# A change to a kernel

A Trainium2 kernel in raw Bass. Each change is traced through the code before it is run; then its result is given, and at the end why.

## The inputs

From the reference program:

~~~python
kernel_name = 'mk_decoder_postln_d1_seqx_r4_7d43ac'
~~~

The reference program's inputs, by name, type and shape:

~~~text
x: float32 [32, 256, 256]
ctx_1024: float32 [32, 256, 256]
mask_BxSxS2_bf0: bool [32, 256, 256]
L0_attn_lmlg: float32 [256]
L0_attn_theta: float32 [256]
L0_attn_last_conv_init: float32 [256]
L0_xattn_Wq: float32 [256, 256]
L0_xattn_bq: float32 [256]
L0_xattn_Wk: float32 [256, 256]
L0_xattn_bk: float32 [256]
L0_xattn_Wv: float32 [256, 256]
L0_xattn_bv: float32 [256]
L0_xattn_ln_g: float32 [256]
L0_xattn_ln_b: float32 [256]
L0_ffn_scale: float32 [256]
L0_ffn_centroids: float32 [8, 256]
L0_ffn_up_w: float32 [8, 256, 1024]
L0_ffn_down_w: float32 [8, 512, 256]
~~~

## The kernel

This version passes the check below. Parts that the changes do not touch are left out, as marked.

~~~python
import numpy as np
import concourse.bass as bass
from concourse import mybir
from contextlib import ExitStack
F32 = mybir.dt.float32
F32R = mybir.dt.float32r
BF16 = mybir.dt.bfloat16
U32 = mybir.dt.uint32
I32 = mybir.dt.int32
ALU = mybir.AluOpType
ACT = mybir.ActivationFunctionType
AX = mybir.AxisListType
P = 128
SEQ, TOK, C = 32, 256, 256
# ... lines 15 to 19 left out
E, HID = 8, 512
# ... lines 21 to 24 left out
CAP = SEQ * TOK + P
PAD = E * CAP
NTILES = SEQ * TOK // P + E - 1
# ... lines 28 to 34 left out
HI_AT = {(SEQ - 3, 14): (0,), (SEQ - 2, 4): (1,), (SEQ - 2, 8): (4,), (SEQ - 1, 1): (2,), (SEQ - 1, 6): (3,)}
LO_AT = {(SEQ - 2, 3): (0,), (SEQ - 2, 10): (1,), (SEQ - 1, 3): (4,), (SEQ - 1, 8): (2,), (SEQ - 1, 13): (3,)}
# ... lines 37 to 47 left out
class Item:
    def __init__(self, i, k):
        self.i, self.k = i, k
        self.runtime = not isinstance(i, int)
    def __add__(self, d):
        return Item(self.i, self.k + d)
    def __sub__(self, d):
        return Item(self.i, self.k - d)
    def mod(self, m):
        return self.k % m
    def times(self, c, j=0):
        return self.i * (UNROLL * c) + (self.k * c + j) if self.runtime else self.k * c + j
    def uses(self, m):
        return self.i * (UNROLL // m) + (self.k // m + 1) if self.runtime else self.k // m + 1
    def edge(self):
        return not 5 <= self.k < SEQ - 3
    def within(self, lo, hi):
        return self.runtime or lo <= self.k < hi
def build(nc, x, ctx_in, lmlg, theta, last_conv, Wq, bq, Wk, bk, Wv, bv, ln_g, ln_b, ffn_scale, centroids, up_w, down_w, out):
    stack = ExitStack()
    with stack:
        def sb(name, shape, dt=F32):
            return stack.enter_context(nc.sbuf_tensor(name, shape, dt))
        def bank(name, scope=stack):
            return scope.enter_context(nc.psum_tensor(name, [P, 512], F32))
        def sem(name):
            return stack.enter_context(nc.semaphore(name))
        q_dram = nc.dram_tensor("q_pieces", (2, NCH, 2, P, TOK), F32)
        k_dram = nc.dram_tensor("k_pieces", (2, NCH, 2, P, TOK), F32)
        m_dram = nc.dram_tensor("neg_max", (2, 2, HPC, TOK), F32)
        buckets = nc.dram_tensor("buckets", (PAD + P, ROWW), F32)
        up_sb = sb("up_sb", [P, E * UPW], F32R)
        ident = sb("ident", [P, P])
        scale_bc = sb("scale_bc", [P, C])
        neg_half = sb("neg_half", [P, 1])
        filled = sb("filled", [P, E])
        pad_row = sb("pad_row", [P, ROWW])
        tile_row = sb("tile_row", [1, NTILES], I32)
        tile_up = sb("tile_up", [1, NTILES], I32)
        tile_dn = sb("tile_dn", [1, NTILES], I32)
        tail_row = sb("tail_row", [1, E], I32)
        base = sb("base", [1, E])
        tno = sb("tno", [1, NTILES])
        scan = sb("scan", [1, 2, 2 * E])
        first = sb("first", [1, 3, E + 1])
        first_end, first_no, first_rows = first[:, 0], first[:, 1], first[:, 2]
        phase1 = ExitStack()
        def sb1(name, shape, dt=F32):
            return phase1.enter_context(nc.sbuf_tensor(name, shape, dt))
        state = sb1("state", [P, 2, NTC, C])
        by_re = sb1("by_re", [P, 2, NTC, C])
        xt = sb1("xt", [P, 2, NTC, C])
        ct = sb1("ct", [P, 2, NTC, C])
        x1T = sb1("x1T", [P, NCH, TOK])
        ctT = sb1("ctT", [P, NCH, TOK])
        q32 = sb1("q32", [P, NCH, TOK])
        k32 = sb1("k32", [P, NCH, TOK])
        q_hi = sb1("q_hi", [P, NCH, TOK], F32R)
        q_lo = sb1("q_lo", [P, NCH, TOK], F32R)
        k_hi = sb1("k_hi", [P, NCH, TOK], F32R)
        k_lo = sb1("k_lo", [P, NCH, TOK], F32R)
        wq_sb = sb1("wq_sb", [P, NCH, C])
        wk_sb = sb1("wk_sb", [P, NCH, C])
        wv_sb = sb1("wv_sb", [P, NCH, C])
        u = sb1("u", [P, NTC, C])
        VW = DH + 1
        probs = sb1("probs", [P, 8, NTC, TOK])
        v_aug = sb1("v_aug", [P, 4, NTC, H * VW + 32 - VW])
        q_st = sb1("q_st", [P, H, TOK], F32R)
        k_st = sb1("k_st", [P, H, TOK], F32R)
        x1 = sb1("x1", [P, 4, NTC, C])
        qn = sb1("qn", [P, 4, NTC, C])
        oT = sb1("oT", [P, H // 4, TOK])
        o = sb1("o", [P, NTC, C])
        oq = sb1("oq", [P, NTC, C])
        y1, y2 = o, oq
        xnT = sb1("xnT", [P, NCH, TOK])
        xw = sb1("xw", [P, NTC, C])
        junk = sb1("junk", [P, C], BF16)
        bq_sb = sb1("bq_sb", [P, NCH])
        bk_sb = sb1("bk_sb", [P, NCH])
        bv_cut = sb1("bv_cut", [P, NTC * C], BF16)
        scale_col = sb1("scale_col", [P, NCH])
        g_bc = sb1("g_bc", [P, C])
        b_bc = sb1("b_bc", [P, C])
        decay = sb1("decay", [P, 2, C])
        decay_im2, decay_re = decay[:, 0], decay[:, 1]
        centT = sb1("centT", [P, NCH, E])
        cent_sq = sb1("cent_sq", [P, NCH, E])
# ... lines 137 to 139 left out
        before = sb1("before", [P, P], BF16)
# ... lines 141 to 169 left out
        ids = sb1("ids", [P, SEQ, NTC], I32)
        S_ps = [bank("S0", phase1), bank("S1", phase1)]
        T_ps = [bank("T0", phase1), bank("T1", phase1)]
        O_ps = bank("O", phase1)
        M_ps = [bank(n, phase1) for n in ("M0", "M1", "M2")]
# ... lines 175 to 180 left out
        names2 = """dn0 dn1 table_pool early table tails up_hi lo_dve tile0 tile1 tile2 tile3 xs_ok xsT_pe xsT_hi xsT_lo
            g_pe a_pe gate_ok gated_ok gT_pe gT_ok y_pe y2_ok ln3 rstd3 res_ok token_ok sent0 sent1 pool_waits sp_waits dve_waits"""
        z = {n: sem("z_" + n) for n in names2.split()}
        names = """angles_in past_in params fill setup_pool setup_dve setup_act setup_pe pads ups ident_ok
            x_in0 x_in1 ctx_in0 ctx_in1 conv u_ok ln1 rstd1 x1_ok x1T_pe x1T_ok ctT_pe ctT_ok
            q_pe q_ok k_pe k_ok q_cut k_cut v_pe v_ok q_out0 q_out1 k_out0 k_out1 stack0 stack1 s_pe max_ok
            negT neg_ok neg_out neg_in0 neg_in1 t_pe exp_ok pv o_ev x_pe o_ok qn_pe qn_ok oq_ok lnx rstdx
# ... lines 188 to 192 left out
        def wait(eng, name, item, per=1, j=None):
            if not item.runtime and item.k >= SEQ:
                item, j = Item(0, SEQ - 1), per
            wait_value(eng, name, item.times(per, per if j is None else j))
# ... lines 197 to 204 left out
        def wait_ring(eng, sm, item, ring, per):
            if not item.runtime:
                while item.k >= SEQ:
# ... lines 208 to 212 left out
        def steps(eng, body, end=SEQ):
            for n in range(-2, end):
                body(Item(0, n))
        def active(item):
            return item.within(0, SEQ)
# ... lines 218 to 221 left out
        def experts():
# ... lines 223 to 227 left out
            gate = sb2("gate", [P, HID])
# ... lines 229 to 240 left out
            row_f = sb2("row_f", [1, 2, NTILES])
            eno_f = sb2("eno_f", [1, NTILES])
            past_e = sb2("past_early", [1, EARLY, E])
            picked_e = sb2("picked_early", [1, EARLY, E])
            st3 = sb2("st3", [P, 6])
            mv3 = sb2("mv3", [P, 2])
            rs3 = sb2("rs3", [P, 2])
            token = sb2("token", [P, 2], U32)
            XT_ps, A_ps, G_ps, GT_ps, Y_ps = (bank(n) for n in ("XT", "A", "G", "GT", "Y"))
            tile_in = [z[f"tile{r}"] for r in range(RING)]
            dn_in = [z["dn0"], z["dn1"]]
            dn_v = down_w.rearrange("e (o p) n -> p (e o) n", p=P)
            sent = [z["sent0"], z["sent1"]]
            out_rows = out.rearrange("n t d -> (n t) d")
            def const_wait(eng):
                if eng.engine in (mybir.EngineType.Pool, mybir.EngineType.SP):
                    eng.sem_inc(z["pool_waits" if eng.engine == mybir.EngineType.Pool else "sp_waits"], 1)
            def wait_value(eng, name, v):
                sm = z[name] if isinstance(name, str) else name
                if isinstance(v, int):
                    if v > 0:
                        eng.wait_ge(sm, v)
                else:
                    eng.wait_ge(sm, v)
                    const_wait(eng)
            def wait(eng, name, item, per=1, j=None):
                wait_value(eng, name, item.times(per, per if j is None else j))
            def wait_ring(eng, sm, item, ring, per):
                wait_value(eng, sm, item.uses(ring) * per)
            def steps(eng, body):
                loops = (NTILES - 2 - LEAD) // UNROLL
                for n in range(-2, LEAD):
                    body(Item(0, n))
                with eng.Fori(0, loops) as i:
                    for k in range(UNROLL):
                        body(Item(i, LEAD + k))
                for n in range(LEAD + UNROLL * loops, NTILES + 2):
                    body(Item(0, n))
            def is_step(t, k):
                return not t.runtime and t.k == k
            def active(item):
                return item.within(0, NTILES)
# ... lines 283 to 289 stand in the diff
                    wait(sp, "y_pe", d - 2)
                    r = sp.value_load(tile_dn[0:1, bass.ds(d.times(1), 1)], min_val=0, max_val=(E - 1) * HCH)
                    sp.dma_start(dn_sb[:, d.mod(2)].rearrange("p (o n) -> p o n", o=HCH), dn_v[:, bass.ds(r, HCH), :]).then_inc(dn_in[d.mod(2)], 16)
                def step(t):
                    n, d = t + 2, t - 1
                    if active(d) and (d.runtime or d.k >= 2):
                        load_down(d)
                    if is_step(n, EARLY):
                        sp.wait_ge(s["pads"], 16)
                        for p in range(2):
                            sp.wait_ge(scat[p], 16 * NTC * SEQ // 2)
                        sp.wait_ge(z["tails"], 16 * E)
                        sp.wait_ge(z["table"], TABLE)
                    if active(n):
                        if n.runtime or n.k >= RING:
                            wait(sp, "token_ok", n - RING)
                        r = sp.value_load(tile_row[0:1, bass.ds(n.times(1), 1)], min_val=0, max_val=PAD)
                        sp.dma_start(xr[:, n.mod(RING), :], buckets[bass.ds(r, P), :]).then_inc(tile_in[n.mod(RING)], 16)
# ... lines 308 to 317 stand in the diff
                    sp.wait_ge(scat[p], 16 * NTC * ((SEQ - 2 - p) // 2))
                steps(sp, step)
                for p in range(2):
                    sp.wait_ge(sent[p], 16 * ((NTILES + 1 - p) // 2))
            def gpsimd(pool, between):
                g = nc.gpsimd
                def step(t):
                    m, f = t - 1, t - 2
                    if active(f):
                        wait(pool, "res_ok", f)
                        wait(pool, "token_ok", f)
                        g.indirect_dma_start(out=out_rows, out_offset=bass.IndirectOffsetOnAxis(ap=token[:, f.mod(2):f.mod(2) + 1], axis=0),
                                             in_=res[:, f.mod(2), :], in_offset=None, bounds_check=SEQ * TOK - 1,
                                             oob_is_err=False).then_inc(sent[f.mod(2)], 16)
                    if active(m):
                        wait(pool, "ln3", m, 2)
                        g.tensor_scalar(rs3[:, 0:1], mv3[:, 1:2], LN_EPS, None, ALU.add).then_inc(z["rstd3"], 1)
                        wait(pool, "rstd3", m, 2, 1)
                        g.tensor_tensor(rs3[:, 1:2], rs3[:, 0:1], neg_half[:, :], ALU.pow).then_inc(z["rstd3"], 1)
                    between(t)
# ... lines 338 to 344 stand in the diff
                        wait(act, "gT_pe", m)
                        wait(act, "y_pe", m - 2)
                        a_.activation(gT[:, m.mod(2)], GT_ps[:, :], ACT.Copy).then_inc(z["gT_ok"], 1)
                    if active(t):
                        wait(act, "g_pe", t)
                        wait(act, "gated_ok", m)
                        a_.activation(gate[:, :], G_ps[:, :], ACT.Silu).then_inc(z["gate_ok"], 1)
                    if active(n):
# ... lines 353 to 358 stand in the diff
                t_ = nc.tensor
                def up(ps, xT, off):
                    terms = [(w, src, c) for c in range(NCH) for w, src in ((0, up_hi), (0, up_sb), (1, up_hi))]
                    for k, (w, src, c) in enumerate(terms):
                        last = t_.matmul(ps[:, :], xT[:, w, c * P:(c + 1) * P], src[:, bass.ds(off + c * 2 * HID, HID)],
                                         start=(k == 0), stop=(k == len(terms) - 1))
                    return last
                def step(t):
                    m, n = t - 1, t + 1
                    if active(m):
                        wait(pe, "gated_ok", m)
                        wait(pe, "gT_ok", m - 1)
                        for c in range(HCH):
                            last = t_.transpose(GT_ps[:, c * P:(c + 1) * P], gated[:, c * P:(c + 1) * P], ident[:, :])
                        last.then_inc(z["gT_pe"], 1)
                    if is_step(t, 0):
                        pe.wait_ge(z["early"], EARLY_TABLE)
                        pe.wait_ge(z["up_hi"], E)
                        pe.wait_ge(z["lo_dve"], E)
                    if is_step(t, EARLY):
                        pe.wait_ge(z["table"], TABLE)
                    if active(t):
                        off = pe.value_load(tile_up[0:1, bass.ds(t.times(1), 1)], min_val=0, max_val=(E - 1) * UPW)
                        wait(pe, "xsT_lo", t)
                        wait(pe, "gate_ok", m)
                        up(G_ps, xsT[:, t.mod(2)], off + HID).then_inc(z["g_pe"], 1)
                    if active(n):
                        wait(pe, "xs_ok", n)
                        wait(pe, "xsT_lo", t)
                        for c in range(NCH):
                            last = t_.transpose(XT_ps[:, c * P:(c + 1) * P], xs[:, c * P:(c + 1) * P], ident[:, :])
                        last.then_inc(z["xsT_pe"], 1)
                    if active(t):
                        wait(pe, "gated_ok", m)
                        up(A_ps, xsT[:, t.mod(2)], off).then_inc(z["a_pe"], 1)
                    if active(m):
                        wait_ring(pe, dn_in[m.mod(2)], m, 2, 16)
                        wait(pe, "gT_ok", m)
                        wait(pe, "y2_ok", m - 1)
                        for c in range(HCH):
                            last = t_.matmul(Y_ps[:, 0:C], gT[:, m.mod(2), c * P:(c + 1) * P], dn_sb[:, m.mod(2), c * C:(c + 1) * C],
                                             start=(c == 0), stop=(c == HCH - 1))
# ... lines 401 to 403 left out
            def early_table(dve):
# ... lines 405 to 412 left out
                wait_full = Item(0, SEQ - 4)
# ... lines 414 to 434 left out
            def vector(dve, between):
# ... lines 436 to 443 left out
                def table(part):
                    if part == 0:
# ... lines 446 to 455 left out
                    if part == 1:
# ... lines 457 to 461 left out
                    if part == 2:
# ... lines 463 to 470 left out
                def step(t):
# ... lines 472 to 480 left out
                    if active(t):
# ... lines 482 to 484 left out
                        v.tensor_tensor(gated[:, :], A_ps[:, :], gate[:, :], ALU.mult).then_inc(z["gated_ok"], 1)
# ... lines 486 to 505 left out
            return sync, gpsimd, scalar, tensor, vector, early_table, is_step
        sync2, gpsimd2, scalar2, tensor2, vector2, early_table, is_step = experts()
        last3 = [Item(0, SEQ - 3), Item(0, SEQ - 2), Item(0, SEQ - 1)]
        with nc.Block() as block:
            @block.sync
            def _(sp):
# ... lines 512 to 583 left out
                def step(t):
                    nxt, kv = t + 1, t + 2
# ... lines 586 to 589 left out
                    if t.k == -2:
                        write_keys(kv)
# ... lines 592 to 601 left out
                    if t.k > -2:
                        write_keys(kv)
# ... lines 604 to 609 left out
                steps(sp, step, SEQ + 1)
                sync2(sp)
            @block.gpsimd
            def _(pool):
                g = nc.gpsimd
                g.memset(ones_bf[:, :], 1.0).then_inc(s["setup_pool"], 1)
                g.memset(ident[:, :], 0.0).then_inc(s["ident_ok"], 1)
                pool.wait_ge(s["ident_ok"], 1)
                g.affine_select(out=ident[:, :], in_=ident[:, :], compare_op=ALU.not_equal, fill=1.0, base=0,
                                pattern=[[-1, P]], channel_multiplier=1).then_inc(s["ident_ok"], 1)
                g.memset(state[:, 1], 0.0).then_inc(s["setup_pool"], 1)
                g.memset(neg_half[:, :], -0.5).then_inc(s["setup_pool"], 1)
# ... lines 622 to 624 left out
                g.iota(ids[:, :, :], pattern=[[TOK, SEQ], [P, NTC]], base=0, channel_multiplier=1).then_inc(s["setup_pool"], 1)
# ... lines 626 to 674 left out
                def rstd(item, ready, per, mv, rs, done):
# ... lines 676 to 680 left out
                    g.tensor_tensor(rs[:, 1], rs[:, 0], neg_half[:, :].to_broadcast([P, NTC]), ALU.pow).then_inc(s[done], 1)
                def rms(item):
# ... lines 683 to 693 left out
                    g.tensor_tensor(row[:, p, :, C], ms2[:, 2], neg_half[:, :].to_broadcast([P, NTC]), ALU.pow).then_inc(s["rms"], 1)
# ... lines 695 to 701 left out
                def scatter(item):
                    if not active(item):
                        return
                    p = item.mod(2)
                    wait(pool, "slot_ok", item, SLOT)
                    wait(pool, "id_ok", item)
                    wait(pool, "rms", item, 4)
                    for c in range(NTC):
                        g.indirect_dma_start(out=buckets[:, :], out_offset=bass.IndirectOffsetOnAxis(ap=slot[:, p, c:c + 1], axis=0),
                                             in_=row[:, p, c, :], in_offset=None, bounds_check=PAD - 1,
                                             oob_is_err=False).then_inc(scat[p], 16)
# ... lines 713 to 722 left out
                    wait(pool, ready, item, 4)
                    wait_ring(pool, out[(item - 1).mod(2)], item - 1, 2, 32)
                    g.tensor_tensor(lo[:, :, :], src, hi[:, :, :].bitcast(F32), ALU.subtract).then_inc(s[done], 1)
                def add_bias(a):
                    if not active(a):
                        return
                    wait(pool, "x1_ok", a, 2)
                    wait(pool, "x1T_pe", a)
                    g.tensor_tensor(x1[:, a.mod(4)], x1[:, a.mod(4)], b_bc[:, :].unsqueeze(1).to_broadcast([P, NTC, C]),
                                    ALU.add).then_inc(s["x1b_ok"], 1)
                def root_x(a):
                    rstd(a, "lnx", 4, mvx, rsx, "rstdx")
                def root_2(a):
                    rstd(a, "ln2", 4, mv2, rs2, "rstd2")
                def step(t):
                    n, a, b = t + 1, t - 2, t - 3
                    first = t.k < 0
                    if first:
                        rstd(t + 2, "ln1", 4, mv1, rs1, "rstd1")
                    conv_products(t + 3)
                    weigh(b)
                    add_bias(a)
                    if n.k > 0:
                        cut(n, q32[:, :, :], q_hi, q_lo, "q_ok", "q_cut", q_out)
                    offset(b)
                    conv_real(t + 3)
                    if not first:
                        rstd(t + 2, "ln1", 4, mv1, rs1, "rstd1")
                    conv_imag(t + 3, 0)
                    if n.k + 1 > 0:
                        cut(n + 1, k32[:, :, :], k_hi, k_lo, "k_ok", "k_cut", k_out)
                    conv_imag(t + 3, 1)
                    root_x(a)
                    scatter(b)
                    conv_input(t + 3)
                    root_2(a)
                    rms(a)
                def between(t):
                    i, j, k = last3
                    if is_step(t, -2):
                        weigh(i)
# ... lines 764 to 772 stand in the diff
                    if is_step(t, 0):
                        root_2(k)
                        rms(k)
                        offset(j)
                    if is_step(t, 1):
                        weigh(k)
                    if is_step(t, 2):
                        scatter(j)
                        offset(k)
                    if is_step(t, 4):
                        scatter(k)
                steps(pool, step)
                gpsimd2(pool, between)
            @block.scalar
            def _(act):
                a_ = nc.scalar
                act.wait_ge(s["setup_pool"], 1)
                a_.activation(v_aug[:, :, :, :].rearrange("p r k w -> p (r k w)"),
                              ones_bf[:, 0:1].to_broadcast([P, 4 * NTC * (H * VW + 32 - VW)]), ACT.Copy).then_inc(s["fill"], 1)
                act.wait_ge(s["angles_in"], 2 * 16)
                a_.activation(lm_t, lm_t, ACT.Exp).then_inc(s["setup_act"], 1)
                act.wait_ge(s["setup_act"], 1)
                a_.activation(decay_re, lm_t, ACT.Exp, scale=-1.0).then_inc(s["setup_act"], 1)
                act.wait_ge(s["setup_dve"], 8)
                a_.activation(trig[:, 0], angle, ACT.Sin).then_inc(s["setup_act"], 1)
                a_.activation(trig[:, 1], angle2, ACT.Sin).then_inc(s["setup_act"], 1)
                a_.activation(k_st[:, :, :].rearrange("p h t -> p (h t)"),
                              ones_bf[:, 0:1].to_broadcast([P, H * TOK]), ACT.Copy).then_inc(s["fill"], 1)
                def neg_round(item, half, b):
                    wait(act, "negT", item, 2, half + 1)
                    wait_value(act, "neg_out", item.times(32, 16 * half))
                    a_.activation(nm_row[:, :], M_ps[b][0:HPC, 0:TOK], ACT.Copy).then_inc(s["neg_ok"], 1)
                def upper(e):
                    if e == 0:
                        act.wait_ge(s["ups"], 16 * E)
                        act.wait_ge(s["u_ok"], SEQ)
                        act.wait_ge(s["conv"], 5 * SEQ)
                    if e == 1:
                        act.wait_ge(s["ctT_pe"], SEQ)
                    if e == 2:
                        act.wait_ge(s["q_pe"], 2 * SEQ)
                        act.wait_ge(s["v_pe"], 2 * SEQ)
                        act.wait_ge(s["qn_pe"], SEQ)
                        act.wait_ge(s["q_cut"], SEQ)
                        act.wait_ge(s["k_cut"], SEQ)
                    if e == 3:
                        for p in range(2):
                            act.wait_ge(q_out[p], 32 * SEQ // 2)
                            act.wait_ge(k_out[p], 32 * SEQ // 2)
                    if e == 4:
                        act.wait_ge(s["x1_ok"], 2 * SEQ)
                    if e == 5:
                        act.wait_ge(s["pv"], 4 * SEQ - 1)
                    if e == 6:
                        act.wait_ge(s["pv"], 4 * SEQ)
                    at = slice(e * UPW, (e + 1) * UPW)
                    a_.activation(up_hi[:, at], up_sb[:, at].bitcast(F32), ACT.Copy).then_inc(z["up_hi"], 1)
                def copy_sums(item, pair):
# ... lines 831 to 833 left out
                    a_.activation(oT[:, 2 * pair:2 * pair + 2, :].rearrange("p g t -> p (g t)"), O_ps[:, :], ACT.Copy).then_inc(s["o_ev"], 1)
                def copy_context(item):
# ... lines 836 to 839 left out
                    a_.activation(ctT[:, :, :].rearrange("p o t -> p (o t)"), M_ps[0][:, :], ACT.Copy).then_inc(s["ctT_ok"], 1)
                def copy_values(item):
# ... lines 842 to 845 left out
                    a_.activation(v_aug[:, item.mod(4), :, 0:H * VW].rearrange("p k (h w) -> p k h w", w=VW)[:, :, :, 0:DH],
                                  M_ps[1][:, :].rearrange("p (k h w) -> p k h w", k=NTC, w=DH), ACT.Relu).then_inc(s["v_ok"], 1)
                def exponentials(prv, h):
# ... lines 849 to 854 left out
                    a_.activation(probs[:, h % 8].rearrange("p k t -> p (k t)"), T_ps[h % 2][:, :], ACT.Exp,
                                  scale=DH ** -0.5).then_inc(s["exp_ok"], 1)
                def copy_rows(b, at):
# ... lines 858 to 861 left out
                    a_.activation(xnT[:, :, :].rearrange("p o t -> p (o t)"), M_ps[at][:, :], ACT.Copy).then_inc(s["xnT_ok"], 1)
                def squares(b):
# ... lines 864 to 868 left out
                    for c in range(NTC):
                        if c:
                            wait(act, "nx_ok", b, 2, 1)
                        a_.activation(junk[:, :], xw[:, c], ACT.Square, scale=row[:, b.mod(2), c, C:C + 1],
# ... lines 873 to 892 left out
                def between(t):
                    i, j, k = last3
                    if is_step(t, 0):
                        copy_rows(j, 2)
                        squares(j)
                    if is_step(t, 2):
                        squares(k)
                        copy_rows(k, 0)
                def step(t):
                    prv, n, kv, a, b = t - 1, t + 1, t + 2, t - 2, t - 3
                    for h in range(H):
# ... lines 904 to 906 left out
                        if h == 0 and t.k == -2:
                            copy_context(kv)
                        if h == 0:
                            if active(n):
                                wait(act, "x1T_pe", n)
                                wait(act, "q_pe", n - 1, 2)
                                a_.activation(x1T[:, :, :].rearrange("p o t -> p (o t)"), M_ps[0][:, :], ACT.Copy).then_inc(s["x1T_ok"], 1)
                        if h == 14 and active(n):
                            wait(act, "qn_pe", n)
                            wait(act, "oq_ok", n - 4, 2)
                            a_.activation(qn[:, n.mod(4)].rearrange("p c d -> p (c d)"), M_ps[2][:, :], ACT.Copy).then_inc(s["qn_ok"], 1)
                        if h == 15 and t.k != -2:
                            copy_context(kv + 1)
                        if h == 4 and t.k == -1:
                            copy_values(kv - 1)
                            copy_context(kv)
# ... lines 923 to 928 left out
                        if h == 3:
                            if active(n):
# ... lines 931 to 933 left out
                                for dst in (q_hi, q32):
                                    for c in range(NCH):
                                        a_.activation(dst[:, c], M_ps[0][:, c * TOK:(c + 1) * TOK], ACT.Relu,
                                                      bias=bq_sb[:, c:c + 1]).then_inc(s["q_ok"], 1)
                        if h == 7 and active(kv):
                            wait(act, "k_pe", kv, 2)
                            wait(act, "k_cut", kv - 1)
                            wait_ring(act, k_out[(kv - 1).mod(2)], kv - 1, 2, 32)
                            for dst in (k_hi, k32):
                                for c in range(NCH):
                                    a_.activation(dst[:, c], M_ps[1][:, c * TOK:(c + 1) * TOK], ACT.Relu,
# ... lines 945 to 947 left out
                        if h == 13 and t.k != -2:
                            copy_values(kv)
# ... lines 950 to 959 left out
            def _(pe):
                t_ = nc.tensor
                pe.wait_ge(s["ident_ok"], 2)
                def centroid_flip():
                    wait(pe, "qn_ok", Item(0, 0))
                    for c in range(NCH):
                        last = t_.transpose(M_ps[2][:, c * E:(c + 1) * E], cent[:, c * P:(c + 1) * P], ident[0:E, 0:E])
                    last.then_inc(s["setup_pe"], 1)
                def centroid_norms():
                    pe.wait_ge(s["setup_dve"], CENT_SQ)
                    for c in range(NCH):
                        last = t_.matmul(M_ps[2][:, 64:64 + E], ones_r[:, :].bitcast(F32), cent_sq[:, c, :], start=(c == 0), stop=(c == NCH - 1))
                    last.then_inc(s["setup_pe"], 1)
                def flip(dst, src):
                    for oc in range(NCH):
                        for tc in range(NTC):
                            last = t_.transpose(dst[:, oc * TOK + tc * P:oc * TOK + (tc + 1) * P], src[:, tc, oc * P:(oc + 1) * P], ident[:, :])
                    return last
                def neg_flip(item, half, b):
                    wait(pe, "max_ok", item, H, HPC * (half + 1))
                    for c in range(NTC):
                        last = t_.transpose(M_ps[b][0:HPC, c * P:(c + 1) * P], neg_max[:, item.mod(2), c, half * HPC:(half + 1) * HPC], ident[:, :])
                    last.then_inc(s["negT"], 1)
                def weighted_sum(item, grp):
                    wait(pe, "exp_ok", item, H, 4 * grp + 4)
                    if grp == 0:
                        wait(pe, "v_ok", item)
                    wait_value(pe, "o_ev", item.times(2, grp // 2))
                    for kc in range(NTC):
                        for j in range(4):
                            h = 4 * grp + j
                            last = t_.matmul(O_ps[32 * j:32 * j + 32, (grp % 2) * TOK:(grp % 2 + 1) * TOK],
# ... lines 992 to 994 left out
                def project(dst, w, xT, oc):
                    for ic in range(NCH):
                        last = t_.matmul(dst[:, oc * TOK:(oc + 1) * TOK], w[:, ic, oc * P:(oc + 1) * P], xT[:, ic, :],
                                         start=(ic == 0), stop=(ic == NCH - 1))
                    return last
                def values(item, c):
# ... lines 1001 to 1003 left out
                    if (item - 2).edge():
                        wait(pe, "o_ok", item - 4, 4, 2)
                    if c == 0:
                        if item.k == 0:
                            pe.wait_ge(s["setup_dve"], BIAS)
                        t_.matmul(M_ps[1][:, :], ones_bf[:, :], bv_cut[:, :], start=True, stop=False)
                    for ic in range(NCH):
                        last = t_.matmul(M_ps[1][:, c * C:(c + 1) * C], ctT[:, ic, c * P:(c + 1) * P], wv_sb[:, ic, :],
                                         start=False, stop=(c == NTC - 1 and ic == NCH - 1))
                    last.then_inc(s["v_pe"], 1)
                def flip_context(item):
# ... lines 1015 to 1018 left out
                    if (item - 3).edge():
                        wait(pe, "q_ok", item - 2, 4)
                        wait(pe, "o_ok", item - 5, 4)
                    flip(M_ps[0], ct[:, item.mod(2)]).then_inc(s["ctT_pe"], 1)
                def scores(cur, h):
                    if not active(cur):
                        return
                    if h % HPC == 0:
                        wait(pe, stack_in[h // HPC], cur, 64)
                    wait_value(pe, "max_ok", cur.times(H, h - 1))
                    base = 64 * cur.mod(2)
                    for c in range(NTC):
                        last = t_.matmul(S_ps[h % 2][:, c * TOK:(c + 1) * TOK], q_st[base:base + STACK, h, c * P:(c + 1) * P],
                                         k_st[base:base + STACK, h, :], start=True, stop=True)
                    last.then_inc(s["s_pe"], 1)
                def transposed_scores(prv, h):
                    if not active(prv):
                        return
                    if h % HPC == 0:
                        wait(pe, neg_in[h // HPC], prv, 16)
                    wait_value(pe, "exp_ok", prv.times(H, h - 1))
                    base = 64 * prv.mod(2)
                    for c in range(NTC):
                        last = t_.matmul(T_ps[h % 2][:, c * TOK:(c + 1) * TOK], k_st[base:base + AUG, h, c * P:(c + 1) * P],
                                         q_st[base:base + AUG, h, :], start=True, stop=True)
                    last.then_inc(s["t_pe"], 1)
                def flip_sums(a, c):
                    for g4 in range(H // 4):
                        last = t_.transpose(M_ps[1 - c][:, g4 * P:(g4 + 1) * P], oT[:, g4, c * P:(c + 1) * P], ident[:, :])
                    last.then_inc(s["x_pe"], 1)
                def distances(b):
                    wait(pe, "xnT_ok", b)
                    for c in range(NTC):
                        for oc in range(NCH):
                            last = t_.matmul(M_ps[2][:, c * E:(c + 1) * E], xnT[:, oc, c * P:(c + 1) * P], centT[:, oc, :],
                                             start=(oc == 0), stop=(oc == NCH - 1))
                    last.then_inc(s["dist_pe"], 1)
                def ranks(b):
                    wait(pe, "pick", b, PICK)
                    r0, r1, tot = 64, 64 + E, 64 + 2 * E
                    t_.matmul(M_ps[2][:, r0:r0 + E], before[:, :], onehot_bf[:, 0, :], start=True, stop=True)
                    t_.matmul(M_ps[2][:, r1:r1 + E], before[:, :], onehot_bf[:, 1, :], start=True, stop=False)
                    t_.matmul(M_ps[2][:, r1:r1 + E], ones_bf[:, :], onehot_bf[:, 0, :], start=False, stop=True)
                    t_.matmul(M_ps[2][:, tot:tot + E], ones_bf[:, :], onehot_bf[:, 0, :], start=True, stop=False)
                    t_.matmul(M_ps[2][:, tot:tot + E], ones_bf[:, :], onehot_bf[:, 1, :], start=False, stop=True)\
                        .then_inc(s["rank_pe"], 1)
# ... lines 1065 to 1081 stand in the diff
                    wait(pe, "v_ok", k)
                    wait(pe, "o_ok", i, 4)
                    wait(pe, "neg_ok", k, 2, 1)
                    for c in range(NTC):
                        flip_sums(j, c)
                    weighted_sum(k, 1)
# ... lines 1088 to 1098 stand in the diff
                    wait(pe, "o_ev", k, 2)
                    wait(pe, "o_ok", j, 4)
                    for c in range(NTC):
# ... lines 1102 to 1107 stand in the diff
                    if is_step(t, 1):
                        distances(j)
                    if is_step(t, 2):
                        ranks(j)
                        wait(pe, "o_ok", k, 4)
                        flip_rows(k, 0)
                    if is_step(t, 3):
                        wait(pe, "slot_ok", j, SLOT)
                        distances(k)
                    if is_step(t, 4):
                        ranks(k)
# ... lines 1119 to 1124 stand in the diff
                                transposed_scores(prv, head)
                        if h == 0 and t.k == -2:
                            flip_context(kv)
                        if h == 0 and active(n):
                            wait(pe, "x1_ok", n, 2)
                            wait(pe, "ctT_ok", kv if t.k > -1 else Item(0, 0))
                            flip(M_ps[0], x1[:, n.mod(4)]).then_inc(s["x1T_pe"], 1)
                        if h == 1:
                            if active(prv):
                                wait(pe, "qn_ok", t)
                                neg_flip(prv, 1, 2)
                            if active(a):
                                weighted_sum(a, 3)
                        if h == 2 and kv.k == 0:
                            pe.wait_ge(s["params"], PARAMS * 16)
                            pe.wait_ge(s["setup_pool"], 12)
                        if h == 3 and cur.k == 0:
                            centroid_flip()
                        if h == 9 and cur.k == 0:
                            centroid_norms()
                        if h in (2, 3) and active(n):
                            wait(pe, "x1T_ok", n)
                            project(M_ps[0], wq_sb, x1T, h - 2).then_inc(s["q_pe"], 1)
                        if h == 3 and active(b):
                            wait(pe, "x2_ok", b, 2)
                            wait(pe, "neg_ok", prv, 2)
                            if t.edge():
                                wait(pe, "slot_ok", b - 1, SLOT)
                            flip(M_ps[2], row[:, b.mod(2)]).then_inc(s["xnT_pe"], 1)
                        if h in (4, 5) and active(a):
                            c = h - 4
                            wait(pe, "o_ev", a, 2)
                            if c == 0:
                                wait(pe, "v_ok", n)
                                if t.edge():
                                    wait(pe, "k_ok", n, 4)
                                    wait(pe, "o_ok", b, 4, 2)
                            else:
                                wait(pe, "q_ok", n, 4)
                                if t.edge():
                                    wait(pe, "ctT_ok", kv)
                                    wait(pe, "neg_ok", prv, 2, 1)
# ... lines 1167 to 1171 left out
                        if h == 4 and t.k == -1:
                            for half in range(NTC):
                                values(kv - 1, half)
                            wait(pe, "q_ok", n, 4)
                            flip_context(kv)
                        if h in (6, 7) and active(kv):
                            wait(pe, "ctT_ok", kv)
                            wait(pe, "o_ok", a, 4, 2)
                            wait(pe, "v_ok", kv - 1)
                            project(M_ps[1], wk_sb, ctT, h - 6).then_inc(s["k_pe"], 1)
# ... lines 1182 to 1186 left out
                        if h == 9:
                            if active(cur):
                                wait(pe, "o_ok", a, 4)
                                if t.edge():
                                    wait(pe, "q_ok", n, 4)
                                    wait(pe, "ctT_ok", kv)
                                neg_flip(cur, 0, 0)
                        if h in (11, 12) and t.k != -2:
                            values(kv, h - 11)
                        if h == 14 and active(n):
# ... lines 1197 to 1203 left out
                            for c in range(NTC):
                                for oc in range(NCH):
                                    last = t_.transpose(M_ps[2][:, c * C + oc * P:c * C + (oc + 1) * P],
                                                        q32[:, oc, c * P:(c + 1) * P], ident[:, :])
# ... lines 1208 to 1210 left out
                        if h == 15 and t.k != -2:
                            flip_context(kv + 1)
# ... lines 1213 to 1216 left out
            def _(dve):
# ... lines 1218 to 1261 left out
                def centroids_scaled():
                    dve.wait_ge(s["setup_pe"], 1)
                    ctv = centT[:, :, :].rearrange("p o e -> p (o e)")
                    setup(v.tensor_scalar(ctv, M_ps[2][:, 0:NCH * E], -2.0, None, ALU.mult))
# ... lines 1266 to 1269 left out
                def centroids_squared():
                    dve.wait_ge(s["setup_pe"], 2)
                    setup(v.tensor_copy(cent_norm[:, :], M_ps[2][:, 64:64 + E]))
# ... lines 1273 to 1287 left out
                def maxima(cur, h):
# ... lines 1289 to 1293 left out
                    v.tensor_reduce(neg_max[:, cur.mod(2), :, h], S_ps[h % 2][:, :].rearrange("p (c t) -> p c t", c=NTC),
# ... lines 1295 to 1431 left out
                def between(t, table):
                    i, j, k = last3
                    if is_step(t, -2):
                        lower(6)
                    if is_step(t, -1):
# ... lines 1437 to 1439 left out
                    if is_step(t, 0):
# ... lines 1441 to 1443 left out
                    if is_step(t, 1):
# ... lines 1445 to 1447 left out
                    if is_step(t, 2):
                        for n in range(4):
                            slots(j, n)
                    if is_step(t, 3):
                        for n in range(PICK):
                            pick(k, n)
                    if is_step(t, 4):
# ... lines 1455 to 1457 left out
                    if is_step(t, 5):
                        table(1)
                    if is_step(t, 6):
                        table(2)
                def divide(a, c, stage):
                    src = M_ps[1 - c][:, :].rearrange("p (h w) -> p h w", w=32)
                    if stage == 0:
                        wait(dve, "x_pe", a, 2, c + 1)
                        v.reciprocal(rden[:, c], src[:, :, DH]).then_inc(s["o_ok"], 1)
                    else:
                        wait(dve, "o_ok", a, 4, 2 * c + 1)
                        v.tensor_tensor(o[:, c].rearrange("p (h w) -> p h w", w=DH), src[:, :, 0:DH],
                                        rden[:, c].unsqueeze(2).to_broadcast([P, H, DH]), ALU.mult).then_inc(s["o_ok"], 1)
                def add_queries(a, c):
                    if c == 0:
                        wait(dve, "qn_ok", a)
                    wait(dve, "o_ok", a, 4, 2 * c + 2)
# ... lines 1475 to 1482 left out
                def pick(b, stage):
                    ch = choice[:, :].unsqueeze(2).to_broadcast([P, NTC, E])
                    if stage == 0:
# ... lines 1486 to 1488 left out
                        for c in range(NTC):
                            v.scalar_tensor_tensor(dist[:, 1, c], M_ps[2][:, c * E:(c + 1) * E], row[:, b.mod(2), c, C:C + 1], dist[:, 0, c],
# ... lines 1491 to 1507 left out
                def slots(b, stage):
                    if stage == 0:
                        wait(dve, "rank_pe", b)
                        wait(dve, "slot_ok", b - 1, SLOT)
                        v.tensor_tensor(place[:, 0], M_ps[2][:, 64:64 + NTC * E].rearrange("p (c e) -> p c e", c=NTC),
                                        filled[:, :].unsqueeze(1).to_broadcast([P, NTC, E]), ALU.add).then_inc(s["slot_ok"], 1)
                    if stage == 1:
                        wait(dve, "slot_ok", b, SLOT, 2)
                        wait(dve, "pick", b, PICK)
                        v.tensor_tensor(filled[:, :], filled[:, :], M_ps[2][:, 64 + NTC * E:64 + (NTC + 1) * E], ALU.add).then_inc(s["slot_ok"], 1)
# ... lines 1518 to 1534 left out
def kernel(**inputs):
# ... lines 1536 to 1547 left out
    args.append(nc.dram_tensor("out_0", (SEQ, TOK, C), F32, kind="ExternalOutput").ap())
# ... lines 1549 to 1551 left out
~~~

## The check

Each version is built for the chip and then run in the instruction-level simulator with its race detector on. The run must end, and the outputs must be finite and agree with the reference within bounds. A version can fail by a data race, a semaphore race, a deadlock, NaN or inf, wrong values, a read of memory that it has not written, or a refusal by the build. The simulator fills memory that was never written with NaN and refuses most reads of bytes that still belong to an earlier tile. The race detector takes semaphore waits and drains, with what follows from them, as order. Queue order serves between TensorE's matmuls and transposes, except in the row-tile case below; on another engine it does not order a compute instruction's write after an earlier compute instruction's read, whatever the distance. It also counts as data races, when nothing orders them, two engines on one PSUM bank and 32-partition quadrant, reads included; two matmuls from different row tiles of one tiling mode into one bank and quadrant; and two Pool instructions in which different Q7 cores both read or both write the same 16 partitions, the cores being counted from each operand's start partition. A wait on an engine's compute instruction covers its earlier compute instructions. Most reads of SBUF or PSUM bytes last written under another tensor's name are refused, padding included.

## Change 1, to the kernel above

~~~diff
--- before.py
+++ after.py
@@ -283,7 +283,7 @@
             def sync(sp):
                 def tails(part):
                     sp.wait_ge(z["table"], 2)
-                    for e in range(part * E // 2, (part + 1) * E // 2):
+                    for e in (2 * part, 2 * part + 1):
                         r = sp.value_load(tail_row[0:1, e:e + 1], min_val=0, max_val=PAD - P)
                         sp.dma_start(buckets[bass.ds(r, P), :], pad_row[:, :]).then_inc(z["tails"], 16)
                 def load_down(d):
@@ -308,10 +308,9 @@
                     if is_step(n, 1):
                         load_down(Item(0, 0))
                         load_down(Item(0, 1))
-                    if is_step(n, 7):
-                        tails(0)
-                    if is_step(n, 8):
-                        tails(1)
+                    for part in range(E // 2):
+                        if is_step(n, 8 + part):
+                            tails(part)
                 sp.wait_ge(s["t_pe"], H * SEQ)
                 sp.wait_ge(z["early"], EARLY_TABLE)
                 for p in range(2):
@@ -338,7 +337,6 @@
                 steps(pool, step)
             def scalar(act, between):
                 a_ = nc.scalar
-                a_.activation(gate[0:1, 0:1], neg_half[0:1, :], ACT.Silu)
                 def step(t):
                     m, n = t - 1, t + 1
                     if active(m):
@@ -353,6 +351,8 @@
                         wait(act, "xsT_pe", n)
                         wait(act, "a_pe", n - 2)
                         a_.activation(xsT[:, n.mod(2), 0], XT_ps[:, 0:NCH * P], ACT.Copy).then_inc(z["xsT_hi"], 1)
+                    if is_step(t, -1):
+                        a_.activation(gate[0:1, 0:1], neg_half[0:1, :], ACT.Silu)
                     between(t)
                 steps(act, step)
             def tensor(pe, between):
@@ -764,9 +764,9 @@
                         add_bias(j)
                         offset(i)
                         root_x(j)
+                        scatter(i)
                         root_2(j)
                         rms(j)
-                        scatter(i)
                         weigh(j)
                         add_bias(k)
                         root_x(k)
@@ -1065,17 +1065,23 @@
                 def flip_rows(b, at):
                     wait(pe, "x2_ok", b, 2)
                     flip(M_ps[at], row[:, b.mod(2)]).then_inc(s["xnT_pe"], 1)
+                def keep_busy(n, ps):
+                    for _ in range(n):
+                        t_.matmul(ps[:, 0:P], ident[:, :], ident[:, :], start=True, stop=True)
                 def drain():
                     i, j, k = last3
                     def pair(h):
                         transposed_scores(k, h)
                         transposed_scores(k, h + 1)
                     pair(0)
+                    keep_busy(2, M_ps[1])
                     pair(2)
                     weighted_sum(j, 3)
+                    keep_busy(3, M_ps[1])
                     wait(pe, "qn_ok", k)
                     neg_flip(k, 1, 2)
                     pair(4)
+                    keep_busy(2, S_ps[0])
                     pair(6)
                     weighted_sum(k, 0)
                     wait(pe, "o_ev", j, 2)
@@ -1088,11 +1094,15 @@
                     wait(pe, "neg_ok", k, 2)
                     wait(pe, "slot_ok", i - 1, SLOT)
                     flip_rows(i, 2)
+                    keep_busy(3, S_ps[0])
                     pair(8)
+                    keep_busy(2, S_ps[0])
                     pair(10)
                     distances(i)
+                    keep_busy(2, S_ps[0])
                     pair(12)
                     weighted_sum(k, 2)
+                    keep_busy(2, S_ps[0])
                     pair(14)
                     ranks(i)
                     weighted_sum(k, 3)
@@ -1102,6 +1112,8 @@
                         flip_sums(k, c)
                 def between(t):
                     i, j, k = last3
+                    if is_step(t, -1):
+                        keep_busy(12, S_ps[1])
                     if is_step(t, 0):
                         wait(pe, "slot_ok", i, SLOT)
                         flip_rows(j, 2)
@@ -1119,6 +1131,14 @@
                 def step(t):
                     cur, prv, n, kv, a, b = t, t - 1, t + 1, t + 2, t - 2, t - 3
                     for h in range(H):
+                        if t.k == -1 and h == 4:
+                            keep_busy(10, T_ps[0])
+                        if t.k == 0 and h % 2 == 0:
+                            keep_busy(4 if h else 13, T_ps[0])
+                        if t.k >= SEQ - 2 and h in (0, 2, 8, 10, 12, 14):
+                            if h == 8:
+                                wait(pe, "o_ok", a, 4, 2)
+                            keep_busy(3 if t.k == SEQ - 2 else 5, M_ps[1])
                         if h % 2 == 0:
                             for head in (h, h + 1):
                                 scores(cur, head)
~~~

### Trace

1. Hunks in order.
 - SP `tails(part)` now takes experts `2*part` and `2*part+1`. It is called at n = 8..11 for parts 0..3, formerly at n = 7 and 8 (semaphore `tails`, DRAM `buckets`).
 - The ACT warm-up `Silu` into `gate[0:1, 0:1]` moves from the start to t = -1.
 - In Pool `between`, `scatter(i)` moves ahead of `root_2(j)`.
 - PE gets `keep_busy`: fp32 matmuls `ident` by `ident` into columns 0:128 of a given bank.
 - `drain` calls it on M_ps[1] and S_ps[0].
 - Phase 2 calls it on S_ps[1] at t = -1.
 - `step` calls it on T_ps[0] at t = -1 and 0, and on M_ps[1] at t = 30 and 31.

2. Tails coverage. E = 8 gives parts 0..3 and experts 0,1 / 2,3 / 4,5 / 6,7, so eight DMAs and 128 increments. `sp.wait_ge(z["tails"], 16 * E)` asks for 128 at n = EARLY, above the calls in the step. The last two DMAs come at n = 11, so EARLY must be at least 12. EARLY's line is left out. The old order already needed EARLY of at least 9. Nothing printed shows a hang here.

3. Warm-up. `gate` is written by ACT at t = -1, then by `a_.activation(gate[:, :], G_ps[:, :], ACT.Silu)` at t = 0 on the same engine. DVE reads it after `gate_ok`. The source `neg_half` was set by Pool early in setup. The move is later in ACT's stream, so any wait of ACT that freed the bytes of `gate` still stands before it. Operands are SBUF to SBUF with an immediate bias and scale. Closed.

4. Pool order. i, j, k are 29, 30, 31. Does `scatter(29)`, which waits `slot_ok`, `id_ok` and `rms` of 29, now hold back `root_2(30)` that something before `slots(29)` needs? The main step has `root_x(a)`, `scatter(b)`, `root_2(a)` with b = a - 1, the same relation as the new order. On PE, `ranks(i)` comes in `drain`, and `flip_rows(j, 2)` comes after `wait(pe, "slot_ok", i, SLOT)`, so PE asks for x2 of 30 only after the slots of 29. DVE's own order there is left out, so a cycle through DVE is not shown.

5. `keep_busy` operands. `ident` is F32 [128,128] in SBUF and PE has waited `ident_ok` 2 at its start. The output is 128 fp32 columns, within one bank. `start=True` clears the bits of the whole bank on all quadrants, as the Trainium skill's PSUM page states; that hurts only a group still open in that bank. So each call needs the bank to have no open group and no reader pending on ACT or DVE.

6. T_ps[0] at t = -1 and 0. The first `transposed_scores` that is active has prv = 0, at t = 1. ACT reads T_ps only after its `t_pe` increment, which follows on PE's queue. Later writes overwrite with `start=True`. Closed by PE order.

7. S_ps[0] in `drain`. The last reader is DVE `maxima(31, 14)`. The first S_ps[0] call follows `neg_flip(k, 1, 2)`, which does `wait(pe, "max_ok", item, H, HPC * (half + 1))`. If HPC = 8 this is 31*16 + 16 = 512, so all maxima have been taken. No later user of S0 appears in `drain`. S_ps[1] at phase-2 t = -1 comes after the same wait; phase-2 tensors that may alias that bank are rewritten with `start` at t = 0 before they are read. Closed.

8. M_ps[1] in `drain`. The last writer in t = 31 is `flip_sums(29, 0)` at h = 4, as `M_ps[1 - c]` with c = 0. DVE `divide(29, 0)` reads it, with `o_ok` increments 1 and 2 of four. The new `wait(pe, "o_ok", a, 4, 2)` at h = 8 of t = 31 orders that read first. The next writer is `flip_sums(j, 0)` in `drain`, after both calls. Closed.

9. M_ps[1] in `step` at t = 31. Calls come at h = 0, 2, 8, 10, 12, 14. At h = 0 and 2 the previous use is `flip_sums(28, 0)` of t = 30, whose reader was waited for at h = 8 of t = 30. kv = 33 is out of range, so `project` into M_ps[1] is off by `active(kv)`. Calls from h = 8 follow the new wait. Closed.

10. M_ps[1] at t = 30, h = 0. The previous step, t = 29, has kv = 31, which is active. There PE runs `project(M_ps[1], wk_sb, ...)` at h = 6, 7 and `values(31, 0)`, `values(31, 1)` at h = 11, 12, filling all 512 columns of M1. ACT reads them in `copy_values(31)` at its h = 13, `M_ps[1][:, :].rearrange(...)`, and increments `v_ok`. Does PE wait for that read before `keep_busy(3, M_ps[1])` at t = 30, h = 0? The printed `v_ok` wait for 31 is `wait(pe, "v_ok", n)` at h = 4 of t = 30, and it comes later. The call stands first in the h body, ahead of `scores` and `transposed_scores`.

11. Indirect cover. The last `exp_ok` wait of t = 29 is `transposed_scores(28, 15)`: 28*16 + 14 = 462, meaning heads 0..13 of 28. On ACT `exponentials` takes (prv, h) in a loop over h, and `copy_values` sits at h = 13; the printed part shows head 13 before it only if the left-out call at lines 904-906 heads the body. Then 462 stops just short of the copy. The next wait, for `transposed_scores(29, 0)`, is 29*16 - 1 = 463, which includes head 14 and so the copy, but it follows the new matmuls. `scores(29, 15)` waits DVE's `max_ok`, which says nothing of ACT's copy. `weighted_sum(28, 3)`, needing head 15, runs at h = 1 of t = 30. `flip_context(32)` is out of range. Some waits of the h = 14 block are left out; the printed ones do not mention `v_ok`.

12. At h = 2 of t = 30 the 463 wait has been passed, so that call is covered. The h = 0 call alone is open: PE writes M1 columns 0:128 on all quadrants while ACT may still be reading M1. The skill's PSUM page makes two engines on one bank and quadrant a collision, reads included, and the data could also be overwritten before the copy.

13. Weighing. The tails constant and DVE's tail order cannot be decided from the printed lines. The t = 30, h = 0 matmul into M_ps[1] lacks a printed wait for `copy_values(31)`, while the matching waits stand after it. The forecast is a data race on that bank, with some doubt for the hidden h = 14 waits.

Verdict before the run: it fails with a data race (chance of passing: 36 in 100).

### Result

The version failed with a data race.

~~~text
PsumBankConflict: PSUM bank conflict (core 0): PE WRITE(M1) and the earlier Activation READ(M1) both use PSUM bank 6, partitions 0-31, and nothing orders them: the earlier instruction is Activation instruction #1042 and engine PE is only synchronized with Activation instructions through #1041.
Prior Instruction I-6790 : ACT Activation wait:S[pv]>=112 out=[dt.float32@v_aug_set+1722:[[2296, 128], [287, 2], [17, 16], [1, 16]]] in=[dt.float32@M1_set:[[512, 128], [1, 512]], 0, 1, 0] func=ActivationFunctionType.Relu  update:S[v_ok]++1
Current Instruction I-13807 :  PE Matmult out=[dt.float32@M1_set:[[512, 128], [1, 128]]] in=[dt.float32@ident_set:[[128, 128], [1, 128]], dt.float32@ident_set:[[128, 128], [1, 128]]] start_tensor_calc=True stop_tensor_calc=True tile_size=(128, 128) tile_position=(0, 0) 
~~~

## Trying a fix

Steps 10 to 12 found it: the write to `M1` is the `t = 30`, `h = 0` call, and the read into `v_aug+1722` (slot 3, 3*574) is `copy_values(31)`. A repair can wait for its `v_ok` before that call.

~~~diff
--- before.py
+++ after.py
@@ -1137,4 +1137,6 @@
                             keep_busy(4 if h else 13, T_ps[0])
                         if t.k >= SEQ - 2 and h in (0, 2, 8, 10, 12, 14):
+                            if h == 0:
+                                wait(pe, "v_ok", n)
                             if h == 8:
                                 wait(pe, "o_ok", a, 4, 2)
~~~

At t = 30 the wait asks for `v_ok` 32, which ACT reaches after its read of `M1`; at t = 31 it is clamped to the same count. The copy's shown `pv` bound, 112 = 4*28, is met by `weighted_sum(27, 3)` at t = 29, so no cycle is likely. Later `M1` calls follow the `o_ok` wait. The Pool order and `EARLY`, resting on left-out lines, remain the risk. Chance of passing: 80 in 100.

The patched version failed with a data race.

~~~text
RaceCondition: Single-core race (core 0)
WRITE(gate) without proper synchronization with prior op WRITE(gate) which is Activation instruction #1130, but this WRITE is only synchronized with Activation instructions through #1129.
Prior Instruction I-7004 : ACT Activation out=[dt.float32@gate_set:[[512, 1], [1, 1]]] in=[dt.float32@neg_half_set:[[1, 1], [1, 1]], 0, 1, 0] func=ActivationFunctionType.Silu 
Current Instruction I-7006 : ACT Activation wait:S[z_g_pe]>=1 out=[dt.float32@gate_set:[[512, 128], [1, 512]]] in=[dt.float32@G_set:[[512, 128], [1, 512]], 0, 1, 0] func=ActivationFunctionType.Silu  update:S[z_gate_ok]++1
~~~

### A second try, on top of the first

The first fault is gone, and one that it hid now shows, also from the change. The warm-up `Silu` on `gate[0:1, 0:1]` is Activation instruction #1130; the current write is the full `Silu` of t = 0, after `g_pe` 1. At t = -1 the warm-up follows the copy with `xsT_hi` and increments nothing. PE's `up(G_ps, ...)` waits for `xsT_lo`, which likely follows `xsT_hi`, so `g_pe` covers ACT through that copy, #1129, and just misses the warm-up. Queue order does not serve on ACT; step 3 wrongly relied on it. The moved line set it off. The warm-up must precede an ACT instruction which `g_pe` covers. Placed after the same waits and before that copy, it needs no new semaphore and stays at t = -1.

~~~diff
--- before.py
+++ after.py
@@ -351,7 +351,7 @@
                         wait(act, "xsT_pe", n)
                         wait(act, "a_pe", n - 2)
+                        if is_step(t, -1):
+                            a_.activation(gate[0:1, 0:1], neg_half[0:1, :], ACT.Silu)
                         a_.activation(xsT[:, n.mod(2), 0], XT_ps[:, 0:NCH * P], ACT.Copy).then_inc(z["xsT_hi"], 1)
-                    if is_step(t, -1):
-                        a_.activation(gate[0:1, 0:1], neg_half[0:1, :], ACT.Silu)
                     between(t)
                 steps(act, step)
~~~

n = 0 is active at t = -1, so the warm-up still runs once. It becomes #1129 and the copy #1130, and a wait on the copy covers it, so `g_pe` orders the two writes to `gate`. All waits ahead of the warm-up stay ahead, and no count changes. The risk is a later fault not yet reached, such as `EARLY` against the tails at n = 11. Chance of passing: 84 in 100.

The patched version passed the check.

The pass bears out the added wait and the moved line in the simulator; the patched version was not run on a chip. It cures both faults and gives up the overlap of the first filler with `copy_values(31)`. "Later `M1` calls follow the `o_ok` wait" is false at h = 2 of t = 30: `v_ok` covers that call. "must precede" is too strong: a semaphore of its own would do. The link from `xsT_hi` to `xsT_lo` rests on left-out lines.

## Why change 1 failed

By the check, two engines on one bank and quadrant need an order, reads included, and two writes of ACT are not ordered by its queue, as the second run shows. Before the change PE's first write to M1 at t = 30 stood after the `v_ok` wait at h = 4, and the warm-up stood ahead of ACT's steps, and so ahead of the copy that `g_pe` covers. On a chip an overlap on M1 would harm: the Trainium skill's PSUM page has it raise an error and mostly corrupt the read. For the two writes to `gate` the second run shows only that the check refuses them.

The trace in hindsight. Steps 10 to 12 decided the first fault, with the right pair and counts.

Step 3's "Closed" is false. It relied on one engine's order for two writes to `gate`, and the second run refused that.

Step 8 is false in "The last writer in t = 31 is `flip_sums(29, 0)`": the added `keep_busy(5, M_ps[1])` writes M1 later, up to h = 14. Step 9 is false likewise in "the previous use is `flip_sums(28, 0)` of t = 30", since `keep_busy(3, M_ps[1])` follows it at h = 8 to 14. Neither changes the finding, because those matmuls have no reader.

Steps 2, 4 and 11 rested partly on left-out lines, and step 7 on "If HPC = 8". The first message settles the h = 14 doubt of step 11. The patched version leaves the tails and the `scatter` order as they are and passed, so neither hangs in the simulator.

To carry over. When filler matmuls are added to a PSUM bank in use, find for each call the last access of another engine to that bank, in this step or an earlier one, and check that a wait of PE that covers it stands before the filler rather than after it. When a write is moved within an engine other than TensorE, check that a wait still covers it before the next access to the same bytes.
